# A change to a kernel

A Trainium2 kernel in raw Bass. Each change is traced through the code before it is run; then its result is given, and at the end why.

## The inputs

From the reference program:

~~~python
kernel_name = 'mk_gnn_ffn_d2_gnn_r16_11a3be'
~~~

The reference program's inputs, by name, type and shape:

~~~text
x: float32 [3125, 256]
src: int32 [53125]
dst: int32 [53125]
L0_gnn_Wq: float32 [256, 256]
L0_gnn_bq: float32 [256]
L0_gnn_Wk: float32 [256, 256]
L0_gnn_bk: float32 [256]
L0_gnn_Wv: float32 [256, 256]
L0_gnn_bv: float32 [256]
L0_gnn_Wp: float32 [256, 256]
L0_gnn_bp: float32 [256]
L0_gnn_ln_g: float32 [256]
L0_gnn_ln_b: float32 [256]
L0_gnn_W1: float32 [1024, 256]
L0_gnn_b1: float32 [1024]
L0_gnn_W2: float32 [256, 1024]
L0_gnn_b2: float32 [256]
L0_ffn_Wg: float32 [256, 8]
L0_ffn_bg: float32 [8]
L0_ffn_W1: float32 [8, 256, 1024]
L0_ffn_b1: float32 [8, 1024]
L0_ffn_W2: float32 [8, 1024, 256]
L0_ffn_b2: float32 [8, 256]
L1_gnn_W1: float32 [256, 512]
L1_gnn_a_src1: float32 [4, 128]
L1_gnn_a_dst1: float32 [4, 128]
L1_gnn_b1: float32 [512]
L1_gnn_W2: float32 [512, 512]
L1_gnn_a_src2: float32 [4, 128]
L1_gnn_a_dst2: float32 [4, 128]
L1_gnn_b2: float32 [512]
L1_gnn_W3: float32 [512, 256]
L1_gnn_a_src3: float32 [1, 256]
L1_gnn_a_dst3: float32 [1, 256]
L1_gnn_b3: float32 [256]
L1_gnn_M1: float32 [256, 256]
L1_gnn_mb1: float32 [256]
L1_gnn_M2: float32 [256, 128]
L1_gnn_mb2: float32 [128]
L1_gnn_M3: float32 [128, 256]
L1_gnn_mb3: float32 [256]
L1_ffn_Wr: float32 [256, 8]
L1_ffn_br: float32 [8]
L1_ffn_ln_g: float32 [8, 256]
L1_ffn_ln_b: float32 [8, 256]
L1_ffn_W1: float32 [8, 256, 1024]
L1_ffn_b1: float32 [8, 1024]
L1_ffn_W2: float32 [8, 1024, 256]
L1_ffn_b2: float32 [8, 256]
~~~

## The kernel

This version passes the check below. Parts that the changes do not touch are left out, as marked.

~~~python
from contextlib import ExitStack
import numpy as np
import concourse.bass as bass
from concourse import mybir
F32, BF16, I32, U32 = mybir.dt.float32, mybir.dt.bfloat16, mybir.dt.int32, mybir.dt.uint32
ALU = mybir.AluOpType
ACT = mybir.ActivationFunctionType
AX = mybir.AxisListType
P = 128
N, C, EDGES = 3125, 256, 53125
TILES = -(-N // P)
LAST = N - (TILES - 1) * P
PAIRS = -(-EDGES // (2 * P))
ITEMS = PAIRS + TILES - 1
SUBS = 2 * ITEMS
SUBP = -(-SUBS // P) * P
BLK = SUBP // P
GB = PAIRS // 2
NOWHERE = 4000
BIG = 1.0e30
# ... lines 21 to 27 stand in the diff
    def __init__(self, eng, sem):
        self.eng, self.sem, self.base, self.local, self.per, self.start, self.turns = eng, sem, 0, 0, None, 0, 0
    def loop(self, turns, per):
        self.start, self.per, self.turns = self.base + self.local, per, turns
        return self
    def at(self, t):
        self.base, self.local = self.start + t * self.per, 0
    def over(self):
        self.base, self.local = self.start + self.turns * self.per, 0
    def mark(self, ins):
        self.local += 1
        assert self.per is None or self.local <= self.per or isinstance(self.base, int), "chain"
        ins.then_inc(self.sem, 1)
    def wait(self):
        self.eng.wait_ge(self.sem, self.base + self.local)
    def __call__(self, ins):
        self.mark(ins)
        self.wait()
    def full(self):
        assert self.local == self.per, (self.local, self.per)
def apart(ph, eng):
    eng.sem_inc(ph.passes, 1)
def ready(t, slots=2):
    return t + slots + 1
def free(t):
    return t + 1
def sweep(eng, n, step):
    with eng.Fori(0, n // 2) as i:
        step(2 * i, 0)
# ... lines 57 to 63 stand in the diff
        for j in order:
# ... lines 65 to 70 stand in the diff
        turn(2 * i, 0, n)
        turn(2 * i, 1, n)
    done = (n - depth) // 2 * 2
    for r in range(n - done):
        turn(done, r, n - done)
def ringed(eng, n, ring, steps):
    assert n % ring == 0
    depth = len(steps) - 1
    steps = [s if s else (lambda t, r, i: None) for s in steps]
    def turn(base, i, r, limit):
        for j, step in enumerate(steps):
            d = r + depth - j
            if d >= 0 and d < limit:
                step(base + d, d % ring, i + d // ring)
# ... lines 85 to 91 left out
class Kit:
    def __init__(self, nc, ctx, ins, out):
        self.nc, self.ctx, self.ins, self.out = nc, ctx, ins, out
        sb, dram = self.sb, self.dram
        self.ps = [ctx.enter_context(nc.psum_tensor(f"ps{i}", [P, 512], F32)) for i in range(8)]
        self.ident = sb("ident", [P, P], F32)
        self.ones = sb("ones", [P, P], F32)
        self.before = sb("before", [P, P], F32)
# ... lines 100 to 103 left out
        self.acc = sb("acc", [P, TILES, ACCW], F32)
# ... lines 105 to 108 left out
        self.is_last = sb("is_last", [P, SUBP], F32)
        self.dst_rows = dram("dst_rows", [SUBP, P], BF16)
        self.src_rows = dram("src_rows", [SUBP, P], BF16)
        self.key_rows = dram("key_rows", [SUBP + 1, P], F32)
        self.off_rows = dram("off_rows", [SUBP, P], F32)
# ... lines 114 to 121 stand in the diff
        return self.nc.dram_tensor(name, shape, dt, kind="Internal").ap()
class Phase:
    def __init__(self, k, name):
        self.k, self.name, self.ctx, self.sems = k, name, ExitStack(), []
        self.passes = self.sem("passes")
# ... lines 127 to 132 left out
    def sem(self, name):
        self.sems.append(self.k.nc.alloc_semaphore(name=f"{self.name}_{name}"))
        return self.sems[-1]
    def sb(self, name, shape, dt=F32):
        return self.ctx.enter_context(self.k.nc.sbuf_tensor(f"{self.name}_{name}", shape, dt))
    def block(self):
        return self.ctx.enter_context(self.k.nc.Block())
def wide(row):
    return row.rearrange("(a c) -> a c", a=1).to_broadcast([P, row.shape[0]])
def phase_constants(k, rstd, shift):
    nc = k.nc
    with Phase(k, "const") as ph:
        cleared, base, link = ph.sem("cleared"), ph.sem("base"), ph.sem("link")
# ... lines 146 to 171 left out
        def _(sp):
# ... lines 173 to 177 left out
            sp.dma_start(k.x[0:LAST, TILES - 1, :], k.ins["x"][(TILES - 1) * P:N, :]).then_inc(loaded[-1], 16)
            sp.wait_ge(loaded[-1], 32)
def phase_items(k):
    nc = k.nc
    tail = EDGES - (PAIRS - 1) * 2 * P
    with Phase(k, "items") as ph:
# ... lines 184 to 187 left out
        turn = ph.sb("turn", [P, 1])
# ... lines 189 to 201 left out
        fed, made, link, stored, rows_out = ph.sem("fed"), ph.sem("made"), ph.sem("link"), ph.sem("stored"), ph.sem("rows_out")
# ... lines 203 to 213 left out
        def _(sp):
# ... lines 215 to 222 left out
            for tab, pad in ((k.dst_rows, padb), (k.src_rows, padb), (k.off_rows, padf)):
                sp.dma_start(tab[SUBS:SUBP, :], pad[0:SUBP - SUBS, :]).then_inc(stored, 16)
            sp.dma_start(k.key_rows[SUBS:SUBP + 1, :], padf[0:SUBP + 1 - SUBS, :]).then_inc(stored, 16)
            sp.wait_ge(rows_out, 2)
            for b, (k0, m) in enumerate(kb):
                for tab, tile in ((k.dst_rows, off_b), (k.src_rows, lo_b), (k.off_rows, offs), (k.key_rows, keys)):
                    sp.dma_start(tab[2 * k0:2 * (k0 + m), :].rearrange("(g s) e -> g (s e)", s=2), tile[0:m, b, :]).then_inc(stored, 16)
            sp.wait_ge(stored, 16 * 12)
        @block.tensor
        def _(pe):
            pe.wait_ge(fed, 1)
            for b in range(2):
                mm = nc.tensor.matmul(k.ps[0][0:TILES - 1, 0:1], passed[0:GB, b, :], k.ones[0:GB, 0:1],
                                      start=(b == 0), stop=(b == 1))
            mm.then_inc(made, 1)
            pe.wait_ge(fed, 2)
            nc.tensor.matmul(k.ps[1][:, 0:ITEMS], k.ones[0:TILES - 1, :], stepped[0:TILES - 1, :], start=True, stop=True)
            for b, (k0, m) in enumerate(kb):
                mm = nc.tensor.matmul(k.ps[2 + b][0:m, 0:1], stepped[0:TILES - 1, k0:k0 + m], k.ones[0:TILES - 1, 0:1],
# ... lines 242 to 244 left out
            for a, arr in enumerate((dst, src)):
                for s in range(2):
                    for b in range(2):
                        mm = nc.tensor.matmul(k.ps[4 + 2 * a + s][:, 0:ITEMS], arr[0:GB, b, s * P:(s + 1) * P],
# ... lines 249 to 251 left out
            for a, arr in enumerate((dst, src)):
                for q, (k0, m) in enumerate(kb):
                    for b in range(2):
                        mm = nc.tensor.matmul(k.ps[[0, 1][a]][0:m, q * 256:q * 256 + 256], sel[0:GB, b, k0:k0 + m],
# ... lines 256 to 310 left out
        self.k, self.src, self.eps, self.rstd, self.shift = k, src, eps, rstd, shift
        self.stats, self.mv, self.both = ph.sb("stats", [P, 5, 6]), ph.sb("mv", [P, 5, 2]), ph.sb("both", [P, TILES, 2])
        self.var_ready, self.root_ready = ph.sem("var_ready"), ph.sem("root_ready")
    def tiles(self, v, c, t0):
        for j in range(5):
            c.mark(v.bn_stats(self.stats[:, j:j + 1, :], self.src[:, t0 + j:t0 + j + 1, 0:C]))
        c.wait()
        for j in range(5):
            c.mark(v.bn_aggr(self.both[:, t0 + j, :], self.stats[:, j, :]))
        c.wait()
# ... lines 321 to 333 left out
        link = ph.sem("link")
# ... lines 335 to 356 left out
def phase_dense(k, name, kb, outs, stage, per_stage, evac, per_evac, loads=(), sb=(), stores=(), exps=None, evac_act=None, ahead=None):
    nc = k.nc
    with Phase(k, name) as ph:
        ph.buf = {n: ph.sb(n, shape, dt) for n, shape, dt in sb}
# ... lines 361 to 363 left out
        staged, turned, copied, made, taken, act_taken = (
            ph.sem(s) for s in ("staged", "turned", "copied", "made", "taken", "act_taken"))
        link_s, link_e, stored = ph.sem("link_s"), ph.sem("link_e"), ph.sem("stored")
        ph.capped, ph.exped, ph.summed, ph.divided = (ph.sem(s) for s in ("capped", "exped", "summed", "divided"))
        pst = [k.ps[0], k.ps[1]]
        pso = [[k.ps[2 + s * len(outs) + j] for j in range(len(outs))] for s in range(2)]
# ... lines 370 to 372 left out
        def _(sp):
# ... lines 374 to 382 left out
            if stores:
                sp.wait_ge(stored, 16 * len(stores))
        @block.vector
        def _(dve):
            dve.sem_inc(staged, 2)
            dve.sem_inc(taken, 2)
            cs = Chain(dve, link_s).loop(TILES, per_stage)
            ce = Chain(dve, link_e).loop(TILES, per_evac)
            if loads:
                dve.wait_ge(loaded, 16 * len(loads))
            def stage_step(t, slot):
                dve.wait_ge(turned, free(t))
                cs.at(t)
                stage(ph, t, slot, staged_tile[:, slot, :], cs).then_inc(staged, 1)
                cs.full()
            def evac_step(t, slot):
                dve.wait_ge(made, ready(t))
                ce.at(t)
                evac(ph, t, slot, pso[slot], ce).then_inc(taken, 1)
                ce.full()
            ph.dve = dve
            if ahead:
                first, second = (lambda t, slot, f=f: f(ph, t, slot) for f in ahead)
# ... lines 406 to 409 left out
        def _(act):
            act.sem_inc(copied, 2)
            def copy_step(t, slot):
                act.wait_ge(turned, ready(t))
                act.wait_ge(made, free(t))
                nc.scalar.copy(turned_tile[:, slot, :], pst[slot][:, 0:kb * P]).then_inc(copied, 1)
# ... lines 416 to 418 left out
            def evac_step(t, slot):
                act.wait_ge(made, ready(t))
                evac_act(t, pso[slot]).then_inc(act_taken, 1)
# ... lines 422 to 425 left out
        def _(pe):
            pe.sem_inc(turned, 2)
            pe.sem_inc(made, 2)
            if loads:
                pe.wait_ge(loaded, 16 * len(loads))
            def turn_step(t, slot):
                pe.wait_ge(staged, ready(t))
                pe.wait_ge(copied, free(t))
                for b in range(kb):
                    mm = nc.tensor.transpose(pst[slot][:, b * P:(b + 1) * P], staged_tile[:, slot, b * P:(b + 1) * P],
                                             k.ident[:])
                mm.then_inc(turned, 1)
            def product_step(t, slot):
                pe.wait_ge(copied, ready(t))
                pe.wait_ge(taken, free(t))
                if evac_act:
                    pe.wait_ge(act_taken, free(t))
                for j, (w, width) in enumerate(outs):
                    wt = ph.buf[w] if isinstance(w, str) else w
                    for b in range(kb):
                        mm = nc.tensor.matmul(pso[slot][j][:, 0:width], turned_tile[:, slot, b * P:(b + 1) * P],
                                              wt[:, b, 0:width], start=(b == 0), stop=(b == kb - 1))
                mm.then_inc(made, 1)
# ... lines 449 to 451 left out
def stage_normed(k, src, rstd, shift):
    def stage(ph, t, slot, dst, c):
# ... lines 454 to 456 left out
def row(buf, t, a, b):
    return buf[:, bass.ds(t, 1), a:b].rearrange("p a c -> p (a c)")
# ... lines 459 to 463 left out
def phase_qkv(k, rstd, shift):
# ... lines 465 to 469 left out
    phase_dense(
        k, "qkv", 2, [("wq", C), ("wkv", 2 * C)], stage_normed(k, k.x, rstd, shift), 0, evac, 1,
        sb=[("wq", [P, 2, C], F32), ("wkv", [P, 2, 2 * C], F32), ("bq", [P, C], F32), ("bkv", [P, 2 * C], F32)],
        loads=[("wq", weights(a["L0_gnn_Wq"])), ("wkv", weights(a["L0_gnn_Wkv"])),
               ("bq", wide(a["L0_gnn_bq"])), ("bkv", wide(a["L0_gnn_bkv"]))],
        stores=tile_stores(k.kv_table, k.acc, 2 * C))
def load_batches(sp, used, credits, tables, row_in, between=lambda: None):
# ... lines 477 to 483 left out
        for slot in range(2):
            sp.wait_ge(used, i * 8 + (4 * slot + 4 + credits))
            load(2 * i + (2 + slot), slot)
def phase_attention_edges(k):
    nc = k.nc
    RING = 8
    S = 4
    W = C + HEADS0
    with Phase(k, "edges0") as ph:
        rows = ph.sb("rows", [P, RING, 2, 2 * C])
        index = ph.sb("index", [P, RING, 2], I32)
        dst_row = ph.sb("dst_row", [P, 2, 4 * 256], BF16)
        minus_p, one_col, warm = ph.sb("minus_p", [P, 1]), ph.sb("one_col", [P, 1]), ph.sb("warm", [P, 1])
        hot_t = ph.sb("hot_t", [P, S, 256])
        hot = ph.sb("hot", [P, S, 2 * P])
        prod = ph.sb("prod", [P, 2, 2 * C])
# ... lines 500 to 506 stand in the diff
        row_in = [ph.sem(f"row_in{s}") for s in range(2)]
        hot_t_made, q_made, multiplied, reduced, clipped, exped, hot_made, weighted, summed, added = (
            ph.sem(s) for s in ("hot_t_made", "q_made", "multiplied", "reduced", "clipped", "exped", "hot_made",
                                "weighted", "summed", "added"))
        link_a, link_h = ph.sem("link_a"), ph.sem("link_h")
        psq, pso = k.ps[0:S], k.ps[S:2 * S]
        block = ph.block()
        @block.sync
        def _(sp):
            def clear_routed():
                sp.wait_ge(consts, 3)
                for j in range(ZERO_DMAS):
                    sp.dma_start(k.routed_in[j * P * per:(j + 1) * P * per, :].rearrange("(p r) c -> p (r c)", p=P),
                                 zero[:]).then_inc(zero_in, 16)
            load_batches(sp, hot_t_made, S, [(k.dst_rows, dst_row)], row_in, clear_routed)
            sp.wait_ge(zero_in, 16 * ZERO_DMAS)
        @block.gpsimd
        def _(pool):
            def gather(t, r, i):
# ... lines 526 to 531 left out
                if isinstance(t, int) and t == 1:
                    nc.gpsimd.memset(k.acc[:, :, 0:W], 0.0).then_inc(cleared, 1)
# ... lines 534 to 539 left out
        def _(act):
# ... lines 541 to 543 left out
            def one_hot_t(t, r, i):
                act.wait_ge(row_in[r // 4], (i + 1) * 16)
                act.wait_ge(q_made, free(t))
                act.activation(hot_t[:, r % S, :], dst_row[:, r // 4, r % 4 * 256:(r % 4 + 1) * 256], ACT.Abs,
                               bias=minus_p[:, 0:1]).then_inc(link_a, 1)
# ... lines 549 to 551 left out
            def exps(t, r, i):
                act.wait_ge(clipped, ready(t, S))
                act.wait_ge(summed, free(t))
                act.activation(out_rows[:, r % S, :, C:W], score[:, r % S, :].rearrange("p (s h) -> p s h", s=2),
                               ACT.Exp).then_inc(exped, 1)
            def one_hot(t, r, i):
                for s in range(2):
                    last = act.activation(hot[:, r % S, s * P:(s + 1) * P], k.iota_row[:, 0:P], ACT.Abs,
                                          bias=k.dst_in[:, bass.ds(2 * t + s, 1)], scale=-1.0)
                last.then_inc(link_h, 1)
# ... lines 562 to 571 left out
        def _(pe):
            pe.sem_inc(q_made, S)
            pe.sem_inc(summed, S)
            def q_of_edges(t, r, i):
                n = pe.value_load(k.item_tile[0:1, bass.ds(t, 1)], min_val=0, max_val=TILES - 1)
                pe.wait_ge(hot_t_made, ready(t, S))
                pe.wait_ge(multiplied, free(t))
                for s in range(2):
                    mm = nc.tensor.matmul(psq[r % S][:, s * C:(s + 1) * C], hot_t[:, r % S, s * P:(s + 1) * P],
                                          row(k.h, n, 0, C), start=True, stop=True)
                mm.then_inc(q_made, 1)
            def sums(t, r, i):
                pe.wait_ge(weighted, ready(t, S))
                pe.wait_ge(exped, ready(t, S))
                pe.wait_ge(hot_made, ready(t, S))
                pe.wait_ge(added, free(t))
                for s in range(2):
                    mm = nc.tensor.matmul(pso[r % S][:, 0:W], hot[:, r % S, s * P:(s + 1) * P], out_rows[:, r % S, s, :],
                                          start=(s == 0), stop=(s == 1))
                mm.then_inc(summed, 1)
            ringed(pe, ITEMS, RING, [q_of_edges, None, None, None, None, sums])
        @block.vector
        def _(dve):
# ... lines 595 to 597 left out
            v.tensor_scalar(minus_p[:], k.iota_p[:], -1.0, None, ALU.mult).then_inc(consts, 1)
            for s in (multiplied, reduced, clipped, weighted, added):
                dve.sem_inc(s, S)
            def stage_index(t, r):
                v.tensor_copy(index[:, r, :], k.src_of[:, bass.ds(2 * t, 2)]).then_inc(indexed, 1)
            def multiply(t, r, i):
                dve.wait_ge(gathered[r], (i + 1) * 32)
                dve.wait_ge(q_made, ready(t, S))
                dve.wait_ge(reduced, t + S - 1)
                v.tensor_tensor(prod[:, r % 2, :], psq[r % S][:, 0:2 * C], rows[:, r, :, 0:C], ALU.mult).then_inc(multiplied, 1)
            def reduce(t, r, i):
                dve.wait_ge(multiplied, ready(t, S))
                dve.wait_ge(exped, free(t))
                v.tensor_reduce(score[:, r % S, :], prod[:, r % 2, :].rearrange("p (g d) -> p g d", d=HD0), AX.X, ALU.add
                                ).then_inc(reduced, 1)
            def clip(t, r, i):
                dve.wait_ge(reduced, ready(t, S))
                v.tensor_scalar(score[:, r % S, :], score[:, r % S, :], 10.0, -10.0, ALU.min, ALU.max).then_inc(clipped, 1)
            def weigh(t, r, i):
                dve.wait_ge(summed, free(t))
                dve.wait_ge(exped, ready(t, S))
# ... lines 619 to 622 left out
            def add(t, r, i):
                n = dve.value_load(k.item_tile[0:1, bass.ds(t, 1)], min_val=0, max_val=TILES - 1)
                dve.wait_ge(weighted, ready(t, S))
                stage_index(t + RING, r)
                dve.wait_ge(summed, ready(t, S))
# ... lines 628 to 636 left out
def phase_attention_out(k, rstd, shift):
    nc, a = k.nc, k.ins
    def stage(ph, t, slot, dst, c):
# ... lines 640 to 642 left out
        return v.tensor_tensor(dst.rearrange("p (h d) -> p h d", d=HD0),
                               row(k.acc, t, 0, C).rearrange("p (h d) -> p h d", d=HD0),
                               den[:, slot, :].rearrange("p (h o) -> p h o", o=1).to_broadcast([P, HEADS0, HD0]), ALU.mult)
    def evac(ph, t, slot, ps, c):
        v, feat = nc.vector, ph.buf["feat"]
        c(v.tensor_scalar(feat[:, slot, :], row(k.x, t, 0, C), rstd[:, bass.ds(t, 1)], shift[:, bass.ds(t, 1)],
                          ALU.mult, ALU.add))
        c(v.tensor_tensor(feat[:, slot, :], feat[:, slot, :], ph.buf["bp"][:], ALU.add))
        return v.tensor_tensor(row(k.h, t, 0, C), ps[0][:, 0:C], feat[:, slot, :], ALU.add)
    phase_dense(k, "proj", 2, [("wp", C)], stage, 2, evac, 2,
                sb=[("wp", [P, 2, C], F32), ("bp", [P, C], F32), ("den", [P, 2, HEADS0], F32), ("feat", [P, 2, C], F32)],
                loads=[("wp", weights(a["L0_gnn_Wp"])), ("bp", wide(a["L0_gnn_bp"]))])
# ... lines 655 to 743 stand in the diff
                sp.dma_start(dst, src).then_inc(f.weights_in, 16)
            sp.wait_ge(f.weights_in, 16 * len(loads))
# ... lines 746 to 775 stand in the diff
            return ctx.enter_context(k.nc.sbuf_tensor(f"{name}_{n}", shape, dt))
        self.logits = sb("logits", [P, TILES, EXPERTS], F32)
        self.share = sb("share", [P, TILES, 2], F32)
        self.place = sb("place", [P, TILES, 2], I32)
        self.expert = sb("expert", [P, 64], I32)
def phase_gate(k, name, r, wg, bg, rstd, shift):
    nc = k.nc
    def stage(ph, t, slot, dst, c):
        for d in (row(k.h, t, 0, C), dst):
            last = nc.vector.tensor_scalar(d, row(k.x, t, 0, C), rstd[:, bass.ds(t, 1)], shift[:, bass.ds(t, 1)],
                                           ALU.mult, ALU.add)
        return last
    def evac(ph, t, slot, ps, c):
        return nc.vector.tensor_tensor(row(r.logits, t, 0, EXPERTS), ps[0][:, 0:EXPERTS], ph.buf["bg"][:], ALU.add)
    phase_dense(k, name, 2, [("wg", EXPERTS)], stage, 0, evac, 0,
                sb=[("wg", [P, 2, EXPERTS], F32), ("bg", [P, EXPERTS], F32)],
                loads=[("wg", weights(wg)), ("bg", wide(bg))])
def phase_route(k, name, r):
    nc = k.nc
    TE = TILES * EXPERTS
    with Phase(k, name) as ph:
# ... lines 797 to 800 left out
        both, incl, pos, tmp = (ph.sb(n, [P, TILES, EXPERTS]) for n in ("both", "incl", "pos", "tmp"))
# ... lines 802 to 804 left out
        count, tiles_f, ends = (ph.sb(n, [P, EXPERTS]) for n in ("count", "tiles_f", "ends"))
        count_i = ph.sb("count_i", [P, EXPERTS], I32)
        placef = ph.sb("placef", [P, TILES, 2])
        of_tile = ph.sb("of_tile", [P, 2, 64])
        link, diff, exped, masked, counted, placed = (ph.sem(s) for s in ("link", "diff", "exped", "masked", "counted", "placed"))
# ... lines 810 to 822 left out
        def _(dve):
# ... lines 824 to 839 left out
            c(v.tensor_tensor(both[:], both[:], real[:].rearrange("p (t a) -> p t a", a=1).to_broadcast([P, TILES, EXPERTS]), ALU.mult))
# ... lines 841 to 845 left out
            v.tensor_tensor(r.share[:, :, 1], r1[:], e2[:], ALU.mult)
            dve.wait_ge(counted, 1)
            total = k.ps[1][:, 0:TE].rearrange("p (t e) -> p t e", e=EXPERTS)
            inner = k.ps[0][:, 0:TE].rearrange("p (t e) -> p t e", e=EXPERTS)
            dve.wait_ge(zeroed, 1)
            for e in range(EXPERTS):
                c.mark(v.tensor_tensor_scan(incl[:, :, e], total[:, :, e], zero[:, 0:TILES], 0.0, ALU.add, ALU.add))
# ... lines 853 to 865 stand in the diff
                c(v.tensor_reduce(placef[:, :, j], tmp[:], AX.X, ALU.add))
            c(v.tensor_copy(r.place[:], placef[:]))
            dve.sem_inc(placed, 1)
            c(v.tensor_scalar(of_tile[:, 0, :], k.iota_row[:, 0:64], ends[:, 0:1], None, ALU.is_ge))
            for e in range(1, EXPERTS - 1):
                c(v.scalar_tensor_tensor(of_tile[:, e % 2, :], k.iota_row[:, 0:64], ends[:, e:e + 1], of_tile[:, (e - 1) % 2, :],
                                         ALU.is_ge, ALU.add))
            v.tensor_copy(r.expert[:], of_tile[:, (EXPERTS - 2) % 2, :])
        @block.gpsimd
        def _(pool):
            pool.wait_ge(placed, 1)
            for t in range(TILES):
                m = P if t < TILES - 1 else LAST
                for j in range(2):
                    nc.gpsimd.indirect_dma_start(k.routed_in, bass.IndirectOffsetOnAxis(ap=r.place[0:m, t, j:j + 1], axis=0),
                                                 k.h[0:m, t, 0:C], None).then_inc(scattered, 16)
            pool.wait_ge(scattered, 16 * 2 * TILES)
# ... lines 883 to 944 stand in the diff
def phase_combine(k, name, r, rstd, shift, last):
    nc = k.nc
    RING = 8
    with Phase(k, name) as ph:
        got = ph.sb("got", [P, RING, C])
        gathered = [ph.sem(f"gathered{i}") for i in range(RING)]
        added, link, stored = ph.sem("added"), ph.sem("link"), ph.sem("stored")
        m = None if last else Moments(k, ph, k.x, 1e-5, rstd, shift)
        block = ph.block()
        steps = [(t, j) for t in range(TILES) for j in range(2)]
# ... lines 955 to 964 left out
        def _(dve):
            v, c = nc.vector, Chain(dve, link)
            for i, (t, j) in enumerate(steps):
# ... lines 968 to 971 left out
                v.scalar_tensor_tensor(k.x[0:m_, t, :], got[0:m_, i % RING, :], r.share[0:m_, t, j:j + 1], k.x[0:m_, t, :],
                                       ALU.mult, ALU.add).then_inc(added, 1)
# ... lines 974 to 983 left out
        def _(sp):
            if last:
                for g in range(TILES // 5):
                    n = 5 if g < TILES // 5 - 1 else 4
                    sp.wait_ge(added, 2 * (5 * g + n))
                    sp.dma_start(k.out[5 * g * P:(5 * g + n) * P, :].rearrange("(t p) c -> p t c", p=P),
                                 k.x[:, 5 * g:5 * g + n, :]).then_inc(stored, 16)
                sp.wait_ge(added, 2 * TILES)
                sp.dma_start(k.out[(TILES - 1) * P:N, :], k.x[0:LAST, TILES - 1, :]).then_inc(stored, 16)
                sp.wait_ge(stored, 16 * (TILES // 5 + 1))
# ... lines 994 to 1002 left out
        def sb(n, shape):
            return ctx.enter_context(k.nc.sbuf_tensor(f"span_{n}", shape, BF16))
# ... lines 1005 to 1007 left out
        self.tail = sb("tail", [P, BLK, P])
        self.in_item = sb("in_item", [P, BLK, P])
        self.carry = sb("carry", [4, SUBP + 1])
        self.down = sb("down", [4, SUBP])
        self.up = sb("up", [4, SUBP])
def phase_spans(k, s, layers):
    nc = k.nc
    flat, at, parts = k.h[:].rearrange("p t c -> p (t c)"), 0, []
    def take(*shape):
# ... lines 1017 to 1023 left out
    with Phase(k, "spans") as ph:
        key, off = ph.sb("key", [P, BLK, P]), ph.sb("off", [P, BLK, P])
        first_next = ph.sb("first_next", [P, BLK])
        first, last_ = ph.sb("first", [4, SUBP + 1]), ph.sb("last", [4, SUBP + 1])
        same, low = ph.sb("same", [P, BLK, P]), ph.sb("low", [P, BLK, P])
        loaded, link, flagged, turned = ph.sem("loaded"), ph.sem("link"), ph.sem("flagged"), ph.sem("turned")
# ... lines 1030 to 1032 left out
        def _(sp):
# ... lines 1034 to 1041 left out
            for w, vecs, _, wt, av in parts:
                sp.dma_start(wt, weights(w)).then_inc(w_loaded, 16)
                for i, vec in enumerate(vecs):
                    sp.dma_start(av[:, i, :], wide(vec.rearrange("h d -> (h d)"))).then_inc(w_loaded, 16)
# ... lines 1046 to 1048 left out
        def _(dve):
# ... lines 1050 to 1083 left out
            for w, (vec, _), wa, wt, av in parts:
                heads, width = vec.shape
# ... lines 1086 to 1104 left out
        self.rows = buf["shared"][:, 0:ring * 2 * self.W].rearrange("p (r s w) -> p r s w", s=2, w=self.W)
# ... lines 1106 to 1113 left out
def phase_gat_dense(k, g, kb, w, wa, ahead, stage, sb, loads):
    nc = k.nc
    H, D = g.H, g.D
# ... lines 1117 to 1129 left out
def phase_gat_scores(k, g):
    nc, H = k.nc, g.H
    RING = 8
    HT = H * TILES
    with Phase(k, f"gat{g.n}_scores") as ph:
        rows = ph.sb("rows", [P, 2, 2, 4 * 256], BF16)
# ... lines 1136 to 1142 left out
        hots, chosen, made, masked, picks, dst_taken, cut, link = (
            ph.sem(s) for s in ("hots", "chosen", "made", "masked", "picks", "dst_taken", "cut", "link"))
# ... lines 1145 to 1231 left out
        turned, masked, scanned, ends_in, carried, cins, passed, back_out, taken, shifted, exped, link = (
            ph.sem(n) for n in ("turned", "masked", "scanned", "ends_in", "carried", "cins", "passed", "back_out", "taken",
                                "shifted", "exped", "link"))
# ... lines 1235 to 1316 left out
def phase_gat_edges(k, g):
    nc, H, D = k.nc, g.H, g.D
    S = 4
    RING = 2 * S if H == 1 else S
# ... lines 1321 to 1323 left out
    B = g.W - A + H + 1
    with Phase(k, f"gat{g.n}_edges") as ph:
        rows = [g.rows[:, r] for r in range(RING)]
# ... lines 1327 to 1346 left out
            def scale(t, r, i):
                slot = r % S
                act.wait_ge(bare, ready(t, S))
                act.wait_ge(summed, free(t))
                for s in range(2):
                    for h in range(H - by_act, H):
                        last = act.mul(hot[:, slot, s, h, :], hot[:, slot, s, H, :],
                                       g.of_src[:, h, bass.ds(2 * t + s, 1)])
                last.then_inc(scaled, 1)
# ... lines 1356 to 1416 left out
        link, shifted, exped = ph.sem("link"), ph.sem("shifted"), ph.sem("exped")
# ... lines 1418 to 1444 left out
        v, part = nc.vector, ph.buf["part"]
# ... lines 1446 to 1461 left out
            last = v.scalar_tensor_tensor(ph.buf["part"][:, slot, h * D:(h + 1) * D], row(k.h, t, a, b), g.own[:, h, bass.ds(t, 1)],
                                          row(k.acc, t, a, b), ALU.mult, ALU.add)
        last.then_inc(ph.summed, 1)
    def divide(ph, t, slot):
        part = ph.buf["part"][:, slot, :]
# ... lines 1467 to 1478 left out
        return v.tensor_tensor(dst, ph.buf["part"][:, slot, :], ph.buf["neg"][:, slot, :], ALU.add)
# ... lines 1480 to 1508 left out
    heads, width = a["L1_gnn_a_src1"].shape
# ... lines 1510 to 1518 left out
        ahead, stage, sb, loads, kb = None, stage_normed(k, k.x, rstd, shift), [], [], C // P
# ... lines 1520 to 1531 left out
    rstd, shift = k.sb("rstd", [P, TILES], F32), k.sb("shift", [P, TILES], F32)
# ... lines 1533 to 1571 left out
~~~

## The check

Each version is built for the chip and then run in the instruction-level simulator with its race detector on. The run must end, and the outputs must be finite and agree with the reference within bounds. A version can fail by a data race, a semaphore race, a deadlock, NaN or inf, wrong values, a read of memory that it has not written, or a refusal by the build. The simulator fills memory that was never written with NaN and refuses most reads of bytes that still belong to an earlier tile.

## Change 1, to the kernel above

~~~diff
--- before.py
+++ after.py
@@ -21,7 +21,8 @@
 HEADS0, HD0 = 8, 32
 HID = 1024
 EXPERTS = 8
-SLOTS_X = (2 * N + EXPERTS * (P - 1)) // P
+GROUP = 2 * P
+SLOTS_X = (2 * N + EXPERTS * (GROUP - 1)) // GROUP
 TABW = 516
 ACCW = 524
 class Chain:
@@ -57,7 +58,7 @@
         step(2 * i + 1, 1)
     if n % 2:
         step(n - 1, 0)
-def staggered(eng, n, steps, order=None):
+def staggered(eng, n, steps, order=None, unrolled=False):
     depth = len(steps) - 1
     order = [j for j in order or range(len(steps)) if steps[j]]
     def turn(base, r, limit):
@@ -65,6 +66,10 @@
             d = r + depth - j
             if 0 <= d < limit:
                 steps[j](base + d, d % 2)
+    if unrolled:
+        for r in range(-depth, n):
+            turn(0, r, n)
+        return
     for r in range(-depth, 0):
         turn(0, r, n)
     with eng.Fori(0, (n - depth) // 2) as i:
@@ -114,8 +119,8 @@
         self.kv_table = dram("kv_table", [TILES * P, 512], F32)
         self.h_table = dram("h_table", [TILES * P, TABW], F32)
         self.h_table3 = dram("h_table3", [TILES * P, 257], F32)
-        self.routed_in = dram("routed_in", [SLOTS_X * P, C], F32)
-        self.routed_out = dram("routed_out", [SLOTS_X * P, C], F32)
+        self.routed_in = dram("routed_in", [SLOTS_X * GROUP, C], F32)
+        self.routed_out = dram("routed_out", [SLOTS_X * GROUP, C], F32)
     def sb(self, name, shape, dt):
         return self.ctx.enter_context(self.nc.sbuf_tensor(name, shape, dt))
     def dram(self, name, shape, dt):
@@ -500,7 +505,7 @@
         score = ph.sb("score", [P, S, 2 * HEADS0])
         out_rows = ph.sb("out_rows", [P, S, 2, W])
         per = 2
-        ZERO_DMAS = SLOTS_X // per
+        ZERO_DMAS = SLOTS_X * GROUP // (P * per)
         zero, zero_in = ph.sb("zero", [P, per * C]), ph.sem("zero_in")
         cleared, consts, indexed = ph.sem("cleared"), ph.sem("consts"), ph.sem("indexed")
         gathered = [ph.sem(f"gathered{r}") for r in range(RING)]
@@ -655,89 +660,105 @@
 class Ffn:
     def __init__(self, ph, sets):
         self.w1, self.w2 = ph.sb("w1", [P, sets, 2, HID]), ph.sb("w2", [P, sets, HID // P, C])
-        self.b1, self.b2 = ph.sb("b1", [P, sets, HID // P]), ph.sb("b2", [P, sets, C])
-        self.g, self.b = ph.sb("g", [P, sets, 2]), ph.sb("b", [P, sets, 2])
-        self.rows, self.turned = ph.sb("rows", [P, 2, C]), ph.sb("turned", [P, 2, 2, P])
-        self.hidden = ph.sb("hidden", [P, 2, HID // P, P])
+        self.b1 = ph.sb("b1", [P, EXPERTS, HID // P])
+        self.rows, self.turned = ph.sb("rows", [P, 2, 2, C]), ph.sb("turned", [P, 2, 2, GROUP])
+        self.hidden = ph.k.acc[:].rearrange("p t w -> p (t w)")[:, 0:2 * HID // P * GROUP].rearrange("p (s j n) -> p s j n", s=2, j=HID // P)
         self.rows_ready, self.turns, self.copies = ph.sem("rows_ready"), ph.sem("turns"), ph.sem("copies")
         self.ups, self.gelus, self.downs, self.taken = (ph.sem(s) for s in ("ups", "gelus", "downs", "taken"))
         self.rows_in, self.up_in, self.down_in = ([ph.sem(f"{n}{s}") for s in range(2)] for n in ("rows_in", "up_in", "down_in"))
         self.warm = ph.sb("warm", [P, 1])
-        self.weights_in = ph.sem("weights_in")
-def ffn_tensor(k, f, pe, n, wait_rows, wait_up, wait_down, multi):
+        self.weights_in, self.biases_turned = ph.sem("weights_in"), ph.sem("biases_turned")
+BANKS = HID // P // 2
+def ffn_tensor(k, f, pe, n, wait_rows, wait_up, wait_down, multi, tail=GROUP):
     nc = k.nc
-    pst, psh = [k.ps[0], k.ps[1]], [[k.ps[2], k.ps[3]], [k.ps[4], k.ps[5]]]
-    pso = [k.ps[6], k.ps[7]]
-    for s in (f.turns, f.ups, f.downs):
-        pe.sem_inc(s, 2)
+    pst, psh, pso = [k.ps[0], k.ps[1]], k.ps[2:2 + BANKS], [k.ps[6], k.ps[7]]
+    pe.sem_inc(f.turns, 2)
+    pe.sem_inc(f.downs, 2)
+    pe.sem_inc(f.ups, BANKS)
+    def width(t):
+        return tail if isinstance(t, int) and t == n - 1 else GROUP
     def turn(t, slot):
         wait_rows(pe, t, slot)
         pe.wait_ge(f.copies, free(t))
-        for b in range(2):
-            mm = nc.tensor.transpose(pst[slot][:, b * P:(b + 1) * P], f.rows[:, slot, b:C:2], k.ident[:])
+        for s in range(width(t) // P):
+            for b in range(2):
+                mm = nc.tensor.transpose(pst[slot][:, b * GROUP + s * P:b * GROUP + (s + 1) * P],
+                                         f.rows[:, slot, s, b:C:2], k.ident[:])
         mm.then_inc(f.turns, 1)
     def up(t, slot):
+        m = width(t)
         wait_up(pe, t, slot)
         pe.wait_ge(f.copies, ready(t))
-        pe.wait_ge(f.gelus, free(t))
         w = slot if multi else 0
-        for j in range(HID // P):
-            for b in range(2):
-                mm = nc.tensor.matmul(psh[slot][j // 4][:, (j % 4) * P:(j % 4 + 1) * P], f.w1[:, w, b, j:HID:HID // P],
-                                      f.turned[:, slot, b, :], start=(b == 0), stop=(b == 1))
-        mm.then_inc(f.ups, 1)
+        for q in range(BANKS):
+            pe.wait_ge(f.gelus, t * BANKS + q + 1)
+            for j in (2 * q, 2 * q + 1):
+                for b in range(2):
+                    mm = nc.tensor.matmul(psh[q][:, j % 2 * GROUP:j % 2 * GROUP + m], f.w1[:, w, b, j * P:(j + 1) * P],
+                                          f.turned[:, slot, b, 0:m], start=(b == 0), stop=(b == 1))
+            mm.then_inc(f.ups, 1)
     def down(t, slot):
         wait_down(pe, t, slot)
-        pe.wait_ge(f.gelus, ready(t))
+        pe.wait_ge(f.gelus, (t + 2) * BANKS)
         pe.wait_ge(f.taken, free(t))
         w = slot if multi else 0
-        for j in range(HID // P):
-            mm = nc.tensor.matmul(pso[slot][:, 0:C], f.hidden[:, slot, j, :], f.w2[:, w, j, :],
-                                  start=(j == 0), stop=(j == HID // P - 1))
+        for s in range(width(t) // P):
+            for j in range(HID // P):
+                mm = nc.tensor.matmul(pso[slot][:, s * C:(s + 1) * C], f.hidden[:, slot, j, s * P:(s + 1) * P],
+                                      f.w2[:, w, j, :], start=(j == 0), stop=(j == HID // P - 1))
         mm.then_inc(f.downs, 1)
-    staggered(pe, n, [turn, up, down])
-def turned_copy(k, f, dve, wait_up, multi, affine):
+    staggered(pe, n, [turn, up, down], unrolled=not multi)
+def turned_copy(k, f, dve, n, of, tail=GROUP):
     v = k.nc.vector
     dve.sem_inc(f.copies, 2)
     def copy(t, slot):
-        w = slot if multi else 0
-        wait_up(dve, t, slot)
+        m = tail if isinstance(t, int) and t == n - 1 else GROUP
         dve.wait_ge(f.turns, ready(t))
-        dve.wait_ge(f.ups, free(t))
+        dve.wait_ge(f.ups, t * BANKS)
         ps = k.ps[slot]
-        if affine:
+        if of:
+            scale, offset = of(t)
             for b in range(2):
-                last = v.tensor_scalar(f.turned[:, slot, b, :], ps[:, b * P:(b + 1) * P], f.g[:, w, b:b + 1],
-                                       f.b[:, w, b:b + 1], ALU.mult, ALU.add)
+                last = v.tensor_scalar(f.turned[:, slot, b, 0:m], ps[:, b * GROUP:b * GROUP + m], scale(b), offset(b),
+                                       ALU.mult, ALU.add)
         else:
-            last = v.tensor_copy(f.turned[:, slot, :, :], ps[:, 0:2 * P].rearrange("p (b n) -> p b n", b=2))
+            last = v.tensor_copy(f.turned[:, slot, :, 0:m], ps[:, 0:2 * GROUP].rearrange("p (b n) -> p b n", b=2)[:, :, 0:m])
         last.then_inc(f.copies, 1)
     return copy
-def ffn_scalar(k, f, act, n, wait_up, multi):
-    act.sem_inc(f.gelus, 2)
+def ffn_scalar(k, f, act, n, expert, tail=GROUP, unrolled=False):
+    act.sem_inc(f.gelus, BANKS)
     def gelu(t, slot):
-        w = slot if multi else 0
-        wait_up(act, t, slot)
-        act.wait_ge(f.ups, ready(t))
+        m = tail if isinstance(t, int) and t == n - 1 else GROUP
+        e = expert(t)
         act.wait_ge(f.downs, free(t))
-        for j in range(HID // P):
-            last = act.activation(f.hidden[:, slot, j, :], k.ps[2 + 2 * slot + j // 4][:, (j % 4) * P:(j % 4 + 1) * P],
-                                  ACT.Gelu, bias=f.b1[:, w, j:j + 1])
-        last.then_inc(f.gelus, 1)
+        for q in range(BANKS):
+            act.wait_ge(f.ups, (t + 1) * BANKS + q + 1)
+            for j in (2 * q, 2 * q + 1):
+                last = act.activation(f.hidden[:, slot, j, 0:m], k.ps[2 + q][:, j % 2 * GROUP:j % 2 * GROUP + m],
+                                      ACT.Gelu, bias=e(j))
+            last.then_inc(f.gelus, 1)
     act.activation(f.warm[:], k.ones[:, 0:1], ACT.Gelu)
-    sweep(act, n, gelu)
+    if unrolled:
+        for t in range(n):
+            gelu(t, t % 2)
+    else:
+        sweep(act, n, gelu)
 def phase_node_ffn(k, rstd, shift):
     nc, a = k.nc, k.ins
+    groups, tail = -(-TILES // 2), P if TILES % 2 else GROUP
     with Phase(k, "ffn0") as ph:
         f = Ffn(ph, 1)
-        part = ph.sb("part", [P, 2, C])
+        part = ph.sb("part", [P, 2, 2, C])
+        ln_g, ln_b, b2 = ph.sb("g", [P, 2]), ph.sb("b", [P, 2]), ph.sb("b2", [P, C])
+        b1_rows = ph.sb("b1_rows", [HID // P, P])
         link = ph.sem("link")
         block = ph.block()
-        loads = [(f.w1[:, 0], a["L0_gnn_W1"].rearrange("(p b) n -> p b n", b=2)),
-                 (f.w2[:, 0], a["L0_gnn_W2"].rearrange("(p j) n -> p j n", p=P)),
-                 (f.b1[:, 0, :], a["L0_gnn_b1"].rearrange("(p j) -> p j", p=P)), (f.b2[:, 0, :], wide(a["L0_gnn_b2"])),
-                 (f.g[:, 0, :], a["L0_gnn_ln_g"].rearrange("(p b) -> p b", b=2)),
-                 (f.b[:, 0, :], a["L0_gnn_ln_b"].rearrange("(p b) -> p b", b=2))]
+        loads = [(b1_rows[:], a["L0_gnn_b1"].rearrange("(j q) -> j q", q=P)),
+                 (f.w1[:, 0], a["L0_gnn_W1"].rearrange("(p b) n -> p b n", b=2)),
+                 (f.w2[:, 0], a["L0_gnn_W2"].rearrange("(j q) n -> q j n", q=P)),
+                 (b2[:], wide(a["L0_gnn_b2"])),
+                 (ln_g[:], a["L0_gnn_ln_g"].rearrange("(p b) -> p b", b=2)),
+                 (ln_b[:], a["L0_gnn_ln_b"].rearrange("(p b) -> p b", b=2))]
         @block.sync
         def _(sp):
             for dst, src in loads:
@@ -746,30 +767,43 @@
         @block.tensor
         def _(pe):
             pe.wait_ge(f.weights_in, 16 * len(loads))
-            ffn_tensor(k, f, pe, TILES, lambda e, t, s: e.wait_ge(f.rows_ready, ready(t)),
-                       lambda e, t, s: None, lambda e, t, s: None, False)
+            nc.tensor.transpose(k.ps[7][:, 0:HID // P], b1_rows[:], k.ident[0:HID // P, 0:HID // P]).then_inc(f.biases_turned, 1)
+            pe.wait_ge(f.biases_turned, 2)
+            ffn_tensor(k, f, pe, groups, lambda e, t, s: e.wait_ge(f.rows_ready, ready(t)),
+                       lambda e, t, s: None, lambda e, t, s: None, False, tail)
         @block.scalar
         def _(act):
-            act.wait_ge(f.weights_in, 16 * len(loads))
-            ffn_scalar(k, f, act, TILES, lambda e, t, s: None, False)
+            act.wait_ge(f.biases_turned, 1)
+            act.copy(f.b1[:, 0, :], k.ps[7][:, 0:HID // P]).then_inc(f.biases_turned, 1)
+            act.wait_ge(f.biases_turned, 2)
+            ffn_scalar(k, f, act, groups, lambda t: lambda j: f.b1[:, 0, j:j + 1], tail, True)
         @block.vector
         def _(dve):
             v = nc.vector
             dve.sem_inc(f.rows_ready, 2)
             dve.sem_inc(f.taken, 2)
             dve.wait_ge(f.weights_in, 16 * len(loads))
-            c = Chain(dve, link).loop(TILES, 2)
+            c = Chain(dve, link).loop(groups, 2)
+            def tiles(t):
+                return tail // P if isinstance(t, int) and t == groups - 1 else 2
             def stage(t, slot):
                 dve.wait_ge(f.turns, free(t))
-                v.tensor_scalar(f.rows[:, slot, :], row(k.h, t, 0, C), rstd[:, bass.ds(t, 1)], shift[:, bass.ds(t, 1)],
-                                ALU.mult, ALU.add).then_inc(f.rows_ready, 1)
+                for s in range(tiles(t)):
+                    last = v.tensor_scalar(f.rows[:, slot, s, :], row(k.h, 2 * t + s, 0, C), rstd[:, bass.ds(2 * t + s, 1)],
+                                           shift[:, bass.ds(2 * t + s, 1)], ALU.mult, ALU.add)
+                last.then_inc(f.rows_ready, 1)
             def take(t, slot):
+                n = tiles(t)
                 c.at(t)
-                c(v.tensor_tensor(part[:, slot, :], row(k.h, t, 0, C), f.b2[:, 0, :], ALU.add))
+                c(v.tensor_tensor(part[:, slot, 0:n, :], k.h[:, bass.ds(2 * t, n), 0:C],
+                                  b2[:].rearrange("p (a c) -> p a c", a=1).to_broadcast([P, n, C]), ALU.add))
                 dve.wait_ge(f.downs, ready(t))
-                c(v.tensor_tensor(part[:, slot, :], part[:, slot, :], k.ps[6 + slot][:, 0:C], ALU.add))
-                v.tensor_tensor(row(k.x, t, 0, C), row(k.x, t, 0, C), part[:, slot, :], ALU.add).then_inc(f.taken, 1)
-            staggered(dve, TILES, [stage, turned_copy(k, f, dve, lambda e, t, s: None, False, True), None, take])
+                c(v.tensor_tensor(part[:, slot, 0:n, :], part[:, slot, 0:n, :],
+                                  k.ps[6 + slot][:, 0:n * C].rearrange("p (a c) -> p a c", c=C), ALU.add))
+                v.tensor_tensor(k.x[:, bass.ds(2 * t, n), :], k.x[:, bass.ds(2 * t, n), :], part[:, slot, 0:n, :], ALU.add
+                                ).then_inc(f.taken, 1)
+            of = lambda t: (lambda b: ln_g[:, b:b + 1], lambda b: ln_b[:, b:b + 1])
+            staggered(dve, groups, [stage, turned_copy(k, f, dve, groups, of, tail), None, take], unrolled=True)
 class Route:
     def __init__(self, k, ctx, name):
         def sb(n, shape, dt):
@@ -853,13 +887,13 @@
             c.wait()
             c(v.tensor_tensor(pos[:], incl[:], total, ALU.subtract))
             c(v.tensor_tensor(pos[:], pos[:], inner, ALU.add))
-            c(v.tensor_scalar(count[:], incl[:, TILES - 1, :], float(P - 1), None, ALU.add))
+            c(v.tensor_scalar(count[:], incl[:, TILES - 1, :], float(GROUP - 1), None, ALU.add))
             c(v.tensor_copy(count_i[:], count[:]))
-            c(v.tensor_scalar(count_i[:], count_i[:], 7, None, ALU.arith_shift_right))
+            c(v.tensor_scalar(count_i[:], count_i[:], 8, None, ALU.arith_shift_right))
             c(v.tensor_copy(tiles_f[:], count_i[:]))
             c(v.tensor_tensor_scan(ends[:], tiles_f[:], zero[:, 0:EXPERTS], 0.0, ALU.add, ALU.add))
             c(v.tensor_tensor(count[:], ends[:], tiles_f[:], ALU.subtract))
-            c(v.tensor_scalar(count[:], count[:], float(P), None, ALU.mult))
+            c(v.tensor_scalar(count[:], count[:], float(GROUP), None, ALU.mult))
             c(v.tensor_tensor(pos[:], pos[:], count[:].rearrange("p (a e) -> p a e", a=1).to_broadcast([P, TILES, EXPERTS]), ALU.add))
             for j in range(2):
                 c(v.tensor_tensor(tmp[:], pos[:], hot[:, j], ALU.mult))
@@ -883,62 +917,82 @@
 def phase_experts(k, name, r, prefix, norm):
     nc, a = k.nc, k.ins
     w = {n: a[f"{prefix}_{n}"] for n in ("W1", "b1", "W2", "b2")}
-    if norm:
-        w |= {n: a[f"{prefix}_{n}"] for n in ("ln_g", "ln_b")}
     with Phase(k, name) as ph:
         f = Ffn(ph, 2)
-        result = ph.sb("result", [P, 2, C])
+        result = ph.sb("result", [P, 2, 2, C])
+        b1_rows = ph.sb("b1_rows", [EXPERTS * HID // P, P])
+        b2 = ph.sb("b2", [P, EXPERTS, C])
+        scale, offset = ph.sb("scale", [P, EXPERTS, 2]), ph.sb("offset", [P, EXPERTS, 2])
         stored, drained = ph.sem("stored"), ph.sem("drained")
         block = ph.block()
-        up_dmas = 4 if norm else 2
+        smalls = 4 if norm else 2
         def rows_there(e, t, slot):
             e.wait_ge(f.rows_in[slot], (t // 2 + 1) * 16)
         def up_there(e, t, slot):
-            e.wait_ge(f.up_in[slot], (t // 2 + 1) * (16 * up_dmas))
+            e.wait_ge(f.up_in[slot], (t // 2 + 1) * 16)
         def down_there(e, t, slot):
-            e.wait_ge(f.down_in[slot], (t // 2 + 1) * 32)
+            e.wait_ge(f.down_in[slot], (t // 2 + 1) * 16)
+        def expert(eng, t):
+            return eng.value_load(r.expert[0:1, bass.ds(t, 1)], min_val=0, max_val=EXPERTS - 1)
         @block.sync
         def _(sp):
-            def expert(t):
-                return sp.value_load(r.expert[0:1, bass.ds(t, 1)], min_val=0, max_val=EXPERTS - 1)
+            sp.dma_start(b1_rows[:], w["b1"].rearrange("e (j q) -> (e j) q", q=P)).then_inc(f.weights_in, 16)
             def load_rows(t, slot):
                 sp.wait_ge(f.turns, free(t))
-                sp.dma_start(f.rows[:, slot, :], k.routed_in[bass.ds(t * P, P), :]).then_inc(f.rows_in[slot], 16)
+                sp.dma_start(f.rows[:, slot], k.routed_in[bass.ds(t * GROUP, GROUP), :].rearrange("(s p) c -> p s c", p=P)
+                             ).then_inc(f.rows_in[slot], 16)
+                if isinstance(t, int) and t == 0:
+                    sp.dma_start(b2[:], w["b2"].rearrange("(a e) c -> a e c", a=1).to_broadcast([P, EXPERTS, C])).then_inc(f.weights_in, 16)
+                    if norm:
+                        for tile, n_ in ((scale, "ln_g"), (offset, "ln_b")):
+                            sp.dma_start(tile[:], a[f"{prefix}_{n_}"].rearrange("e (p b) -> p e b", b=2)).then_inc(f.weights_in, 16)
             def load_up(t, slot):
-                n, s = expert(t), f.up_in[slot]
-                sp.wait_ge(f.gelus, free(t))
-                sp.dma_start(f.w1[:, slot], w["W1"][bass.ds(n, 1)].rearrange("a (p b) n -> p (a b) n", b=2)).then_inc(s, 16)
-                sp.dma_start(f.b1[:, slot, :], w["b1"][bass.ds(n, 1)].rearrange("a (p j) -> p (a j)", p=P)).then_inc(s, 16)
-                if norm:
-                    for tile, n_ in ((f.g, "ln_g"), (f.b, "ln_b")):
-                        sp.dma_start(tile[:, slot, :], w[n_][bass.ds(n, 1)].rearrange("a (p b) -> p (a b)", b=2)).then_inc(s, 16)
+                n = expert(sp, t)
+                sp.wait_ge(f.ups, t * BANKS)
+                sp.dma_start(f.w1[:, slot], w["W1"][bass.ds(n, 1)].rearrange("a (p b) n -> p (a b) n", b=2)).then_inc(f.up_in[slot], 16)
             def load_down(t, slot):
-                n, s = expert(t), f.down_in[slot]
-                sp.wait_ge(f.taken, free(t))
-                sp.dma_start(f.w2[:, slot], w["W2"][bass.ds(n, 1)].rearrange("a (p j) n -> p (a j) n", p=P)).then_inc(s, 16)
-                sp.dma_start(f.b2[:, slot, :], w["b2"][bass.ds(n, 1)].to_broadcast([P, C])).then_inc(s, 16)
+                n = expert(sp, t)
+                sp.wait_ge(f.downs, free(t))
+                sp.dma_start(f.w2[:, slot], w["W2"][bass.ds(n, 1)].rearrange("a (j q) n -> q (a j) n", q=P)).then_inc(f.down_in[slot], 16)
             staggered(sp, SLOTS_X, [load_rows, load_up, load_down])
         @block.tensor
         def _(pe):
+            pe.wait_ge(f.weights_in, 16 * smalls)
+            nc.tensor.transpose(k.ps[7][:, 0:EXPERTS * HID // P], b1_rows[:], k.ident[0:EXPERTS * HID // P, 0:EXPERTS * HID // P]
+                                ).then_inc(f.biases_turned, 1)
+            pe.wait_ge(f.biases_turned, 2)
             ffn_tensor(k, f, pe, SLOTS_X, rows_there, up_there, down_there, True)
         @block.scalar
         def _(act):
-            ffn_scalar(k, f, act, SLOTS_X, up_there, True)
+            act.wait_ge(f.biases_turned, 1)
+            act.copy(f.b1[:].rearrange("p e j -> p (e j)"), k.ps[7][:, 0:EXPERTS * HID // P]).then_inc(f.biases_turned, 1)
+            act.wait_ge(f.biases_turned, 2)
+            def bias(t):
+                n = expert(act, t)
+                return lambda j: f.b1[:, bass.ds(n, 1), j:j + 1].rearrange("p e j -> p (e j)")
+            ffn_scalar(k, f, act, SLOTS_X, bias)
         @block.vector
         def _(dve):
             dve.sem_inc(f.taken, 2)
+            dve.wait_ge(f.weights_in, 16 * smalls)
+            def affine(t):
+                n = expert(dve, t)
+                return (lambda b: scale[:, bass.ds(n, 1), b:b + 1].rearrange("p e b -> p (e b)"),
+                        lambda b: offset[:, bass.ds(n, 1), b:b + 1].rearrange("p e b -> p (e b)"))
             def take(t, slot):
-                down_there(dve, t, slot)
+                n = expert(dve, t)
                 dve.wait_ge(f.downs, ready(t))
                 dve.wait_ge(drained, free(t))
-                nc.vector.tensor_tensor(result[:, slot, :], k.ps[6 + slot][:, 0:C], f.b2[:, slot, :], ALU.add).then_inc(f.taken, 1)
-            staggered(dve, SLOTS_X, [turned_copy(k, f, dve, up_there, True, norm), None, take])
+                nc.vector.tensor_tensor(result[:, slot], k.ps[6 + slot][:, 0:2 * C].rearrange("p (s c) -> p s c", c=C),
+                                        b2[:, bass.ds(n, 1), :].to_broadcast([P, 2, C]), ALU.add).then_inc(f.taken, 1)
+            staggered(dve, SLOTS_X, [turned_copy(k, f, dve, SLOTS_X, affine if norm else None), None, take])
         @block.gpsimd
         def _(pool):
             pool.sem_inc(drained, 2)
             def store(t, slot):
                 pool.wait_ge(f.taken, ready(t))
-                pool.dma_start(k.routed_out[bass.ds(t * P, P), :], result[:, slot, :]).then_inc(stored, 16)
+                pool.dma_start(k.routed_out[bass.ds(t * GROUP, GROUP), :].rearrange("(s p) c -> p s c", p=P), result[:, slot]
+                               ).then_inc(stored, 16)
                 pool.wait_ge(stored, (t + 1) * 16)
                 pool.sem_inc(drained, 1)
             sweep(pool, SLOTS_X, store)
~~~

### Trace

1. Inventory, in diff order.
   - Constants: GROUP=256, and SLOTS_X is now counted in groups.
   - `staggered` gains `unrolled`.
   - routed_in and routed_out are resized, and ZERO_DMAS is recomputed.
   - Ffn: b1 covers all experts, rows and turned are doubled, hidden becomes a view of k.acc, and biases_turned is new.
   - ffn_tensor: up banks are ps2..ps5, single-buffered, with ups and gelus counted per bank. Down writes ps6/ps7 in two halves.
   - turned_copy and ffn_scalar get new waits and operands.
   - phase_node_ffn: 13 groups with a tail, and b1 turned by the PE through ps7.
   - phase_route: shift 8 and factor GROUP.
   - phase_experts: small tables are loaded once on weights_in, rows go by 256, and the PE, ACT and DVE preambles are new.

2. Sizes. N=3125 gives TILES=25 and LAST=53. SLOTS_X = (6250+2040)//256 = 32, so the buffers have 8192 rows. ZERO_DMAS = 32*256/(256) = 32, each covering P*per = 256 rows, so all 8192 are cleared. In the route, (count+255)>>8 rounds up to groups. Since 32 bounds the sum of the rounded groups, places stay below 8192, and of_tile has 64 columns. The sizes agree.

3. hidden view. `2 * HID // P * GROUP` is 16*256 = 4096 elements, and acc has 25*524 = 13100 per partition. Is acc live in ffn0? proj's `stage` reads it and writes h, and that phase precedes ffn0. The printed ffn0 code reads only h and x. For the later layers the order of phases is in left-out lines, so nothing is concluded there.

4. up and gelu counts. ups starts at 4, and up(t,q) leaves 4+4t+q+1. ACT waits `(t + 1) * BANKS + q + 1`, which is the same number. gelus starts at 4, and gelu(t-1,q) leaves 4t+q+1, exactly what `pe.wait_ge(f.gelus, t * BANKS + q + 1)` asks. At t=0, q=3 the wait is 4, met by the initial increment. Down at t waits 4t+8, the value after gelu(t,3). No bank among ps2..ps5 is touched by two engines at once.

5. Slot reuse. turned at t overwrites t-2. `dve.wait_ge(f.ups, t * BANKS)` needs 4t, the value after up(t-2,3). hidden is guarded by downs >= t+1, the value after down(t-2). load_up waits 4t on ups, and load_down waits t+1 on downs, so w1 and w2 are free. At t=2 these are 8 and 3, matching up(0) and down(0).

6. PSUM groups. In psh[q], j=2q finishes with stop before j=2q+1 starts at column 256. That second start clears has_written bits for the bank, but not data, as the PSUM page of the Trainium skill states. The first sum is finished, so it survives. The same holds for the halves s=0 and s=1 of ps6/ps7. Widths are 2*256 = 512 fp32, one bank.

7. ffn0 layout. w1 takes columns j*128.., w2 is `(j q) n -> q j n`, and b1 as [8,128] transposed gives [q,j], so all three use unit j*128+q. The transpose has K=8 and identity 8x8. Group 12 has tail 128 and stages tile 24 only. Chain uses two marks per t, which fits loop(13,2).

8. ffn0 start. SP issues all six loads with no wait first. PE waits 96, transposes (biases_turned 1), ACT copies (2), and both go on. DVE's rows_ready credits are issued before its weights wait. PE cannot write ps7 again before ACT's copy, because of `pe.wait_ge(f.biases_turned, 2)`. This phase starts.

9. phase_experts start: does every first wait have a producer that can run? On PE, in order:
   `pe.wait_ge(f.weights_in, 16 * smalls)` comes first, then the transpose, then biases_turned >= 2, then `ffn_tensor`, whose body holds `pe.sem_inc(f.turns, 2)`.
   smalls is 2 without norm and 4 with it, so the first wait is for 32 or 64.

10. Who brings weights_in to 32? SP issues b1_rows (+16). Every other increment, for b2 and for scale/offset, sits inside `load_rows` under `if isinstance(t, int) and t == 0`. The first trip of `staggered(sp, 32, ...)` is turn(0,-2,32), where j=0 gives d=0, so load_rows(0,0) runs. Its first line is `sp.wait_ge(f.turns, free(t))`, with free(0) = 1. The b2 DMA comes after it in SP's program.

11. Who brings turns to 1? The only increments printed are `pe.sem_inc(f.turns, 2)` and `mm.then_inc(f.turns, 1)` in turn(), both inside ffn_tensor. PE reaches them only past weights_in >= 32. With only b1_rows issued, weights_in stops at 16. SP stays at turns >= 1 with turns 0, and PE stays at weights_in >= 32 with 16. That is a cycle.

12. Can another engine break it? ACT waits biases_turned >= 1, which PE's transpose must give. DVE increments taken, then waits weights_in >= 32 as well. Pool adds 2 to drained and waits for taken >= 3, while taken is 2. None of them touches turns or weights_in. The phase's semaphores are allocated fresh by `ph.sem`, and no credit to turns precedes the block in what is shown. The cycle stands on every schedule. In the old code PE had no weights wait, so its credits came at once.

13. Remaining places. DVE's `take` adds a PSUM operand and a broadcast SBUF operand, which leaves one tensor input in PSUM. The bias and scale slices are [P,1] in SBUF. Space: hidden leaves the phase (8 KiB saved), while rows, turned and result add 2 KiB each and b2 adds 6 KiB, so growth is small. The ffn0 write to x in group 12 uses ds(24,1), which is within 25.

14. Weighing. ffn0 and the routing arithmetic hold in the printed lines. The first experts phase has a certain circular wait between SP (turns) and PE (weights_in) before any row is loaded. A possible conflict over acc in unseen lines would be less certain. The forecast is a deadlock at the start of phase_experts.

Verdict before the run: it deadlocks (chance of passing: 3 in 100).

### Result

The version deadlocked.

~~~text
DeadlockException: Deadlock detected!
simulate(): machine quiescent with 8 timeline(s) still parked — deadlock:
  Core 0: PE waits for SP, SP waits for PE.
  The program has branches, so an instruction said to be still to come may never run.
  Core 0: PE is stuck at I-4511 (Matmult, kernel.py:961): moe0_experts_weights_in (Sem114) is 16 and must be >= 32. SP I-4340 (DMACopy, kernel.py:945) would add 16, but comes 1 instruction after I-4339, where SP is stuck.
  Core 0: SP is stuck at I-4339 (DMACopy, kernel.py:942): moe0_experts_turns (Sem102) is 0 and must be >= 1. PE I-4513 (EventSemaphore, just after kernel.py:961) would add 2, but comes 1 instruction after I-4511, where PE is stuck; 4 more instructions would add to it.
  Core 0: ACT is stuck at I-4772 (TensorCopy, kernel.py:968): moe0_experts_biases_turned (Sem115) is 0 and must be >= 1. PE I-4511 (Matmult, kernel.py:961) would add 1, but PE is stuck at it; 1 more instruction would add to it.
  Core 0: DVE is stuck at I-4959 (EventSemaphore, just before kernel.py:725): moe0_experts_weights_in (Sem114) is 16 and must be >= 32. SP I-4340 (DMACopy, kernel.py:945) would add 16, but comes 1 instruction after I-4339, where SP is stuck.
  Core 0: PL is stuck at I-16873 (FusedRegOps, just before kernel.py:994): moe0_experts_taken (Sem107) is 2 and must be >= 3. DVE I-5001 (TensorTensor, kernel.py:986) would add 1, but comes 17 instructions after I-4959, where DVE is s
~~~

## Trying a fix

Steps 9 to 11 found this fault: PE I-4511 and DVE wait for moe0_experts_weights_in 32 at 16, while SP I-4340 would supply 16 behind I-4339, which waits for moe0_experts_turns 1 at 0. The small loads must precede that wait. The printed message is cut.

~~~diff
--- before.py
+++ after.py
@@ -938,13 +938,12 @@
         def _(sp):
             sp.dma_start(b1_rows[:], w["b1"].rearrange("e (j q) -> (e j) q", q=P)).then_inc(f.weights_in, 16)
+            sp.dma_start(b2[:], w["b2"].rearrange("(a e) c -> a e c", a=1).to_broadcast([P, EXPERTS, C])).then_inc(f.weights_in, 16)
+            if norm:
+                for tile, n_ in ((scale, "ln_g"), (offset, "ln_b")):
+                    sp.dma_start(tile[:], a[f"{prefix}_{n_}"].rearrange("e (p b) -> p e b", b=2)).then_inc(f.weights_in, 16)
             def load_rows(t, slot):
                 sp.wait_ge(f.turns, free(t))
                 sp.dma_start(f.rows[:, slot], k.routed_in[bass.ds(t * GROUP, GROUP), :].rearrange("(s p) c -> p s c", p=P)
                              ).then_inc(f.rows_in[slot], 16)
-                if isinstance(t, int) and t == 0:
-                    sp.dma_start(b2[:], w["b2"].rearrange("(a e) c -> a e c", a=1).to_broadcast([P, EXPERTS, C])).then_inc(f.weights_in, 16)
-                    if norm:
-                        for tile, n_ in ((scale, "ln_g"), (offset, "ln_b")):
-                            sp.dma_start(tile[:], a[f"{prefix}_{n_}"].rearrange("e (p b) -> p e b", b=2)).then_inc(f.weights_in, 16)
             def load_up(t, slot):
                 n = expert(sp, t)
~~~

SP now issues all 2 or 4 small loads before its first wait, so weights_in reaches 32 or 64 without PE. PE then turns the biases, ACT copies them, and turns receives its credits. No count or buffer size changes. The remaining risk is a fault the deadlock hid in the experts' loops, or a conflict over k.acc in left-out lines; the printed waits recount cleanly, so a pass is likely. Chance of passing: 85 in 100.

The patched version passed the check.

The pass confirms that the patch cures the cycle; the patched version was not run on a chip. "The small loads must precede that wait" is too strong: issuing PE's credit to `turns` before its `weights_in` wait would also break the cycle. The patch gives up only the issue of the first row load ahead of the `b2`, `scale` and `offset` loads. No other printed place shows the slip.

## Why change 1 failed

The rule comes from the code: an initial credit must not stand behind a wait whose producer needs that credit. Before the change PE reached its credits with no such wait.

A chip would hang too (not run): each queue waits for a semaphore increment that is never issued, and the hang guide of the Trainium skill names unsatisfiable semaphore waits as a cause.

The trace in hindsight. The forecast was right, by the true cause. Steps 9 to 11 decided it, and step 12 matches the rest of the message.

One detail in step 3 is false: proj's `stage` reads `acc` but writes its result to `dst`, and it is proj's `evac` that writes `row(k.h, t, 0, C)`. The forecast does not rest on it.

The result settles the doubt in step 9 about norm: for moe0 the wait is 32, so smalls is 2. It is consistent with step 8, since no engine is reported stuck in ffn0, but the order of the phases is not printed. Step 3 left the later use of `acc` open because that order is left out. The deadlocked run does not settle that, but the patched version keeps the same `hidden` view and passed.

To carry over. When a change puts a wait in front of an engine's initial semaphore credits, check that the increments that the wait needs can all come before those credits arrive. Count against the threshold only the increments that need none of those credits, directly or through another engine.
